# A change to a kernel

A Trainium2 kernel in raw Bass. Each change is traced through the code before it is run; then its result is given, and at the end why.

## The inputs

From the reference program:

~~~python
kernel_name = 'mk_audio_tower_d2_tok_audfeat512_r4_128af0'
~~~

The reference program's inputs, by name, type and shape:

~~~text
x: float32 [64, 125, 128]
L0_tok_Wl: float32 [124, 128]
L0_tok_bl: float32 [124]
L0_tok_bias: float32 [128]
L0_tok_Wc: float32 [512, 128, 31]
L0_tok_bc: float32 [512]
L0_tok_W2: float32 [128, 512]
L0_tok_b2: float32 [128]
L0_attn_wq: complex64 [8, 16, 16]
L0_attn_wk: complex64 [8, 16, 16]
L0_attn_wv: complex64 [8, 16, 16]
L0_attn_w1: complex64 [128, 128]
L0_attn_w2: complex64 [128, 128]
L0_attn_gn_scale: float32 [128]
L0_attn_gn_bias: float32 [128]
L0_ffn_Wg: float32 [128, 8]
L0_ffn_W1: float32 [8, 128, 512]
L0_ffn_b1: float32 [8, 512]
L0_ffn_W2: float32 [8, 512, 128]
L0_ffn_b2: float32 [8, 128]
L1_attn_Wq: float32 [128, 512]
L1_attn_Wkv: float32 [128, 1024]
L1_attn_Wo: float32 [512, 128]
L1_attn_mu: float32 [2, 8, 64]
L1_attn_gamma: float32 [128]
L1_attn_beta: float32 [128]
L1_ffn_gate_w: float32 [128, 16]
L1_ffn_gate_b: float32 [16]
L1_ffn_shared_w1: float32 [128, 192]
L1_ffn_shared_b1: float32 [192]
L1_ffn_shared_w2: float32 [96, 128]
L1_ffn_shared_b2: float32 [128]
L1_ffn_shared_act: float32 [5]
L1_ffn_expert_w1: float32 [16, 128, 192]
L1_ffn_expert_b1: float32 [16, 192]
L1_ffn_expert_w2: float32 [16, 96, 128]
L1_ffn_expert_b2: float32 [16, 128]
L1_ffn_expert_act: float32 [16, 5]
~~~

## The kernel

This version passes the check below. Parts that the changes do not touch are left out, as marked.

~~~python
import math
from contextlib import ExitStack
import numpy as np
import concourse.bass as bass
from concourse import mybir
F32 = mybir.dt.float32
F32R = mybir.dt.float32r
ALU = mybir.AluOpType
ACT = mybir.ActivationFunctionType
AX = mybir.AxisListType
NB, T, C = 64, 125, 128
KT, HK = 31, 4
HALF = (KT - 1) // 2
HID = 512
NO = HID // 128
S = T - KT + 1
SP = S + 1
GB = 4
NG = NB // GB
N = GB * SP
# ... lines 21 to 26 left out
E1, FI = 16, 96
# ... lines 28 to 41 left out
        def sb(name, shape, dt=F32):
            return ctx.enter_context(nc.sbuf_tensor("a_" + name, shape, dt))
        def pb(name):
            return ctx.enter_context(nc.psum_tensor("a_" + name, [128, 512], F32))
        def sem(name):
            signals.append(ctx.enter_context(nc.semaphore("a_" + name)))
            return signals[-1]
# ... lines 49 to 65 left out
        w2 = sb("w2", [128, NO, 128])
# ... lines 67 to 492 left out
class Layernorm:
    def __init__(self, nc, ctx, signals, name, ident, eps, p_t, p_x, rows=SP, tiles=GB):
        def sb(n, shape):
            return ctx.enter_context(nc.sbuf_tensor(f"{name}_{n}", shape, F32))
        def sem(n):
            signals.append(ctx.enter_context(nc.semaphore(f"{name}_{n}")))
            return signals[-1]
        self.nc, self.ident, self.eps, self.p_t, self.p_x, self.rows, self.tiles = nc, ident, eps, p_t, p_x, rows, tiles
        self.hg = sb("hg", [128, tiles * rows])
        self.stats = sb("stats", [rows, tiles, 6])
        self.mv = sb("mv", [rows, tiles, 2])
        self.var = sb("var", [rows, tiles])
        self.rstd = sb("rstd", [rows, tiles])
        self.power = sb("power", [rows, tiles])
        self.xn = sb("xn", [rows, tiles, 128])
        self.xT = sb("xT", [128, tiles * rows])
        self.s_hg, self.s_t1, self.s_stats, self.s_mv = sem("hg"), sem("to_rows"), sem("stats"), sem("mean_var")
        self.s_held = sem("dve_waits")
        self.s_var, self.s_rstd, self.s_xn, self.s_t2, self.s_xT = (
            sem("var_eps"), sem("rstd"), sem("xn"), sem("to_columns"), sem("xT"))
    def copy_in(self, dve, g, src, view=lambda ap: ap):
        dve.wait_ge(self.s_t1, g)
        self.nc.vector.tensor_copy(view(self.hg[:, :]), src).then_inc(self.s_hg, 1)
# ... lines 516 to 522 left out
    def statistics(self, dve, g, rows=None):
# ... lines 524 to 536 left out
    def inverse_root(self, pool, g):
        pool.wait_ge(self.s_var, g + 1)
        self.nc.gpsimd.tensor_tensor(self.rstd[:, :], self.var[:, :], self.power[:, :], ALU.pow).then_inc(self.s_rstd, 1)
    def normalise(self, dve, g):
        v = self.nc.vector
        dve.wait_ge(self.s_rstd, g + 1)
        dve.wait_ge(self.s_t2, g)
        for n in range(self.tiles):
            last = v.tensor_scalar(self.xn[:, n, :], self.p_t[0:self.rows, n * 128:(n + 1) * 128], self.mv[:, n, 0:1],
                                   self.rstd[:, n:n + 1], ALU.subtract, ALU.mult)
        last.then_inc(self.s_xn, 1)
# ... lines 548 to 553 left out
    def copy_out(self, act, g, to=None):
        act.wait_ge(self.s_t2, g + 1)
        self.nc.scalar.copy((self.xT if to is None else to)[:, :], self.p_x[:, 0:self.tiles * self.rows]).then_inc(self.s_xT, 1)
def phase_retention(nc, w, hT, ident):
    signals = []
    with ExitStack() as ctx:
        def sb(name, shape, dt=F32):
            return ctx.enter_context(nc.sbuf_tensor("b_" + name, shape, dt))
        def pb(name):
            return ctx.enter_context(nc.psum_tensor("b_" + name, [128, 512], F32))
        def sem(name):
            signals.append(ctx.enter_context(nc.semaphore("b_" + name)))
            return signals[-1]
# ... lines 567 to 573 left out
        w2 = sb("w2", [128, 128])
        gn = sb("gn", [128, 2])
        power = sb("power", [SP, GB * RH])
        xT = [sb(f"xT{i}", [128, N]) for i in range(2)]
        tq = [sb(f"tq{i}", [128, GB, 4, SP]) for i in range(2)]
        val = [sb(f"val{i}", [SP, GB, 2, NJ, 2, 2 * RD]) for i in range(2)]
        gate = [sb(f"gate{i}", [128, N]) for i in range(2)]
# ... lines 581 to 592 left out
        p_t, p_y = pb("p_t"), pb("p_y")
        p_p = [pb("p_p0"), pb("p_p1")]
        p_s = [pb(f"p_s{j}") for j in range(NJ)]
        ln = Layernorm(nc, ctx, signals, "b_ln", ident, LN_EPS, p_t, p_t)
        s_const, s_neg, s_fold, s_sw, s_zero = sem("const"), sem("negated"), sem("folded"), sem("score_w"), sem("zero")
# ... lines 598 to 604 left out
        NQ = 4
# ... lines 606 to 608 left out
        def groups(eng, body):
            body(0, 0)
            body(1, 1)
            with eng.Fori(1, NG // 2 - 1) as pair:
                body(2 * pair, 0)
                body(2 * pair + 1, 1)
            for g in range(NG - 2, NG + 2):
                body(g, g % 2)
# ... lines 617 to 625 left out
        def _(pe):
# ... lines 627 to 646 left out
            def combine(g, s, n):
                pe.wait_ge(s_sm, (g * GB + n + 1) * NJ)
                if n == 0 and exists(g - 1):
                    pe.wait_ge(s_yT, g)
                for i in range(4):
                    for j in range(NJ):
                        last = nc.tensor.matmul(p_y[32 * j:32 * j + 32, n * SP:(n + 1) * SP],
                                                val[s][:, n, i % 2, j, i // 2, :], sm[n % 2][:, j, i * SP:(i + 1) * SP],
                                                start=(i == 0), stop=(i == 3), skip_group_check=True)
                last.then_inc(s_y, 1)
# ... lines 657 to 698 left out
            def body(g, s):
                here, after = exists(g), exists(g + 1)
# ... lines 701 to 754 left out
            def body(g, s):
                if exists(g - 1):
                    act.wait_ge(s_y, g * GB)
                    if exists(g - 2):
                        act.wait_ge(s_ytok, g - 1)
                    nc.scalar.copy(y_T[:, :], p_y[:, 0:N]).then_inc(s_yT, 1)
                    act.wait_ge(s_yc, g)
                    nc.scalar.activation(ysq[:, :, :], yc[:, :, :], ACT.Square).then_inc(s_ysq, 1)
                if exists(g + 1):
                    copy_x(g + 1, 1 - s)
                if exists(g):
                    act.wait_ge(s_gate, g + 1)
                    if exists(g - 2):
                        act.wait_ge(s_prod, g - 1)
                    nc.scalar.activation(gate[s][:, :], p_p[0][:, 0:N], ACT.Silu).then_inc(s_gatec, 1)
                if exists(g + 1):
                    copy_projections(g + 1, 1 - s)
# ... lines 772 to 780 left out
            def body(g, s):
                if exists(g + 1):
                    ln.inverse_root(pool, g + 1)
                if exists(g - 1):
                    pool.wait_ge(s_yve, g)
                    nc.gpsimd.tensor_tensor(yrs[:, :], yve[:, :], power[:, :], ALU.pow).then_inc(s_yrs, 1)
            groups(pool, body)
        @block.vector
        def _(dve):
# ... lines 790 to 846 left out
            def body(g, s):
                here, after = exists(g), exists(g + 1)
# ... lines 849 to 874 left out
def phase_first_mixture(nc, w, hT, ident):
    N, ROWS, NG = WIDE, 128, NB * SP // WIDE
    signals = []
    with ExitStack() as ctx:
        def sb(name, shape, dt=F32):
            return ctx.enter_context(nc.sbuf_tensor("c_" + name, shape, dt))
        def pb(name):
            return ctx.enter_context(nc.psum_tensor("c_" + name, [128, 512], F32))
        def sem(name):
            signals.append(ctx.enter_context(nc.semaphore("c_" + name)))
            return signals[-1]
        NQ = E0 * NF
        SLOTS, LAG = 4, 6
# ... lines 888 to 891 left out
        w2 = sb("w2", [128, NQ, 128])
        b1 = sb("b1", [128, NQ])
# ... lines 894 to 898 left out
        x_hi = [sb(f"x_hi{i}", [128, N], F32R) for i in range(2)]
# ... lines 900 to 908 left out
        both = [sb(f"both{i}", [128, N]) for i in range(SLOTS)]
        p_h = [pb(f"p_h{i}") for i in range(SLOTS)]
        p_o = [pb(f"p_o{i}") for i in range(2)]
        p_t, p_b = pb("p_t"), pb("p_b")
        ln = Layernorm(nc, ctx, signals, "c_ln", ident, LN_EPS, p_t, p_t, rows=ROWS)
        s_const, s_w1in, s_w2in, s_w1hi, s_split = sem("const"), sem("w1_in"), sem("w2_in"), sem("w1_hi"), sem("w1_split")
        s_xhi, s_xlo, s_route, s_top, s_gap, s_odds, s_total, s_first, s_share = (
            sem("x_hi"), sem("x_lo"), sem("gate_logits"), sem("top"), sem("gap"), sem("odds"), sem("total"),
            sem("first_share"), sem("share"))
        s_bc, s_bcc = sem("share_rows"), sem("shares")
        s_up, s_sc, s_ge, s_bo, s_down = sem("up"), sem("scaled"), sem("gelu"), sem("both"), sem("down")
        s_h, s_set, s_b2, s_b2b = sem("h"), sem("set"), sem("b2_sum"), sem("b2_both")
        h_flat = hT[:, :, :].rearrange("p n s -> p (n s)")
        block = ctx.enter_context(nc.Block())
        def groups(eng, body):
            body(0, 0, False, True)
            with eng.Fori(0, NG // 2 - 1) as pair:
                body(2 * pair + 1, 1, True, True)
                body(2 * pair + 2, 0, True, True)
            body(NG - 1, 1, True, False)
# ... lines 929 to 936 left out
        def _(pe):
# ... lines 938 to 944 left out
            def spread(g):
# ... lines 946 to 954 left out
            def up(g, q, s):
# ... lines 956 to 960 left out
            def down(g, q, s):
                pe.wait_ge(s_bo, NQ * g + q + 1 + SLOTS)
                nc.tensor.matmul(p_o[s][:, 0:N], w2[:, q, :], both[q % SLOTS][:, :], start=(q == 0),
                                 stop=(q == NQ - 1)).then_inc(s_down, 1)
# ... lines 965 to 996 left out
        def _(act):
# ... lines 998 to 1005 left out
            def body(g, s, before, after):
                for q in range(NQ):
                    act.wait_ge(s_sc, NQ * g + q + 1 + SLOTS)
                    act.wait_ge(s_bo, NQ * g + q + 1)
                    nc.scalar.activation(hid[q % SLOTS][:, :, :], scaled[q % SLOTS][:, :, :], ACT.Gelu,
                                         bias=b1[:, q:q + 1]).then_inc(s_ge, 1)
                    if after:
                        if q == 12:
                            ln.copy_out(act, g + 1)
                        if q == 24:
                            copy_shares(g + 1, 1 - s)
# ... lines 1017 to 1020 left out
        def _(pool):
# ... lines 1022 to 1025 left out
            def exp_gap(g):
                pool.wait_ge(s_gap, g + 1)
                nc.gpsimd.tensor_tensor(odds[:, :], euler[:, :], gap[:, :], ALU.pow).then_inc(s_odds, 1)
            def body(g, s, before, after):
                for q in range(NQ):
                    pool.wait_ge(s_ge, NQ * g + q + 1 + SLOTS)
                    pool.wait_ge(s_down, NQ * g + q + 1)
                    nc.gpsimd.tensor_tensor(both[q % SLOTS][:, :], hid[q % SLOTS][:, 0, :], hid[q % SLOTS][:, 1, :],
                                            ALU.add).then_inc(s_bo, 1)
                    if after:
                        if q == 6:
                            ln.inverse_root(pool, g + 1)
                        if q == 17:
                            exp_gap(g + 1)
# ... lines 1040 to 1043 left out
        def _(dve):
# ... lines 1045 to 1070 left out
            def scale(g, q, s):
# ... lines 1072 to 1120 left out
def phase_attention(nc, w, hT, ident):
    signals = []
    with ExitStack() as ctx:
        def sb(name, shape, dt=F32):
            return ctx.enter_context(nc.sbuf_tensor("d_" + name, shape, dt))
        def pb(name, shape=(128, 512)):
            return ctx.enter_context(nc.psum_tensor("d_" + name, list(shape), F32))
        def sem(name):
            signals.append(ctx.enter_context(nc.semaphore("d_" + name)))
            return signals[-1]
# ... lines 1131 to 1133 left out
        NT = PB // 2
# ... lines 1135 to 1165 left out
        p_t, p_w, p_pt, p_v = pb("p_t"), pb("p_w"), pb("p_pt"), pb("p_v")
        ln1 = Layernorm(nc, ctx, signals, "d_ln1", ident, LN_EPS, p_t, p_t, rows=128, tiles=NT)
        ln2 = Layernorm(nc, ctx, signals, "d_ln2", ident, LN_EPS, p_w, p_w, rows=128, tiles=NT)
        s_const, s_set, s_proj, s_q, s_k, s_v = (
# ... lines 1170 to 1317 left out
        def _(act):
# ... lines 1319 to 1328 left out
            def key_squares(g, s, t):
# ... lines 1330 to 1333 left out
                for out in (k_sq[t][:, :, :, :, :], k_sq_hi[s][:, b, :, :, :]):
                    for k in range(KINDS):
                        last = nc.scalar.activation(out[:, :, :, k, :].rearrange("p b h j -> p (b h) j"),
                                                    kk[s][:, b, :, k, :].rearrange("p b h j -> p (b h) j"), ACT.Square,
                                                    scale=1.0 if k == 0 else 3.0 ** -0.5)
                last.then_inc(s_ksq, 1)
            def values_out(g, s):
                if exists(g - 2):
                    act.wait_ge(s_pv, NT * (g - 1))
                for t in range(NT):
                    act.wait_ge(s_proj, 10 * g + 9 + t)
                    nc.scalar.copy(val[s][:, t, :], p_p[t][:, :]).then_inc(s_v, 1)
# ... lines 1346 to 1350 left out
            def relu(g, t):
                act.wait_ge(s_s, NT * g + t + 1)
                ps = p_s[:, :, :].rearrange("p b (h k j) -> p (b h) k j", h=NHP, k=KINDS)
                nc.scalar.activation(r0[t][:, :, :, :].rearrange("p b h j -> p (b h) j"), ps[:, :, 0, :], ACT.Relu,
                                     scale=-1.0).then_inc(s_r0, 1)
            def exp(g, t):
                act.wait_ge(s_shift, NT * g + t + 1)
                nc.scalar.activation(dist[t][:, :, :, :], dist[t][:, :, :, :], ACT.Exp, scale=-SCALE).then_inc(s_exp, 1)
            def probs_out(g, t):
# ... lines 1360 to 1363 left out
                nc.scalar.copy(probT[:, :, :], p_pt[:, :].rearrange("p (h i) -> p h i", h=NHP)).then_inc(s_ptc, 1)
# ... lines 1365 to 1404 left out
            act.wait_ge(s_set, 4)
# ... lines 1406 to 1413 left out
        def _(pool):
            nc.gpsimd.memset(ln1.power[:, :], -0.5).then_inc(s_set, 1)
            nc.gpsimd.memset(ln2.power[:, :], -0.5).then_inc(s_set, 1)
            for q in q_bd:
                nc.gpsimd.memset(q[:, :, :, :], 0.0).then_inc(s_set, 1)
            pool.wait_ge(s_set, 4)
            ln1.inverse_root(pool, 0)
            ln1.inverse_root(pool, 1)
            def body(g, s):
                if exists(g + 2):
                    ln1.inverse_root(pool, g + 2)
                if exists(g - 1):
                    ln2.inverse_root(pool, g - 1)
            steps(pool, body)
        @block.vector
        def _(dve):
# ... lines 1430 to 1443 left out
            def distances(g, t):
# ... lines 1445 to 1447 left out
                v.scalar_tensor_tensor(flat(dist[t][:, :, :, :]), ps[:, :, 1, :], -1.0, flat(r0[t][:, :, :, :]),
                                       ALU.mult, ALU.min).then_inc(s_dist, 1)
            def shift(g, t):
# ... lines 1451 to 1456 left out
                v.scalar_tensor_tensor(flat(dist[t][:, :, :, :]), flat(dist[t][:, :, :, :]), 0.0, rowwise(d_low[t][:, :, :]),
                                       ALU.max, ALU.subtract).then_inc(s_shift, 1)
            def probabilities(g, t):
                i = NT * g + t
                dve.wait_ge(s_exp, i + 1)
                v.tensor_reduce(p_sum[t][:, :, :], dist[t][:, :, :, :], AX.X, ALU.add).then_inc(s_sum, 1)
                dve.wait_ge(s_sum, i + 1)
                v.reciprocal(p_inv[t][:, :, :], p_sum[t][:, :, :]).then_inc(s_inv, 1)
# ... lines 1465 to 1470 left out
            def residual(g, s):
# ... lines 1472 to 1475 left out
                v.tensor_tensor(ln2.hg[:, :], p_w[:, 0:M], x_res[s][:, :], ALU.add).then_inc(ln2.s_hg, 1)
            def low_k(g, s, t):
# ... lines 1478 to 1480 left out
                v.tensor_tensor(k_sq_lo[s][:, b, :, :, :].rearrange(flat_k), k_sq[t][:, :, :, :, :].rearrange(flat_k),
                                k_sq_hi[s][:, b, :, :, :].rearrange(flat_k).bitcast(F32), ALU.subtract).then_inc(s_lo, 1)
            def keep(g, s):
# ... lines 1484 to 1486 left out
                v.tensor_copy(x_res[s][:, :], ln1.xT[:, :]).then_inc(s_res, 1)
            def store_h(g):
                dve.wait_ge(ln2.s_t2, g + 1)
                v.tensor_scalar(y2[:, :], p_w[:, 0:M], gb[:, 0:1], gb[:, 1:2], ALU.mult, ALU.add).then_inc(s_y2, 1)
                dve.wait_ge(s_y2, g + 1)
                at = columns(g)
                v.tensor_tensor(at, by_position(y2[:, :]), at, ALU.add).then_inc(s_h, 1)
# ... lines 1494 to 1534 left out
            dve.wait_ge(s_const, CONST)
# ... lines 1536 to 1546 left out
def phase_second_mixture(nc, w, hT, ident, out):
    N, ROWS, NG = WIDE, 128, NB * SP // WIDE
    WN, WS = WIDE // 32, 32
    signals = []
    with ExitStack() as ctx:
        def sb(name, shape, dt=F32):
            return ctx.enter_context(nc.sbuf_tensor("e_" + name, shape, dt))
        def pb(name):
            return ctx.enter_context(nc.psum_tensor("e_" + name, [128, 512], F32))
        def sem(name):
            signals.append(ctx.enter_context(nc.semaphore("e_" + name)))
            return signals[-1]
        NE = E1 + 1
        NT = E1 * FI // 128 + 1
        rows_of = [128] * (NT - 1) + [FI]
        LAG = 4
# ... lines 1563 to 1568 stand in the diff
        w2 = sb("w2", [128, NT, 128])
        b1 = sb("b1", [128, 2, NT])
        b2 = sb("b2", [NE, 128])
# ... lines 1572 to 1585 stand in the diff
        logit = sb("logit", [ROWS, GB, E1])
        top = sb("top", [ROWS, GB, 8])
        want1 = sb("want1", [ROWS, GB, 8])
        want2 = sb("want2", [ROWS, GB, 8])
        less1 = sb("less1", [ROWS, GB, E1])
        less2 = sb("less2", [ROWS, GB, E1])
        hot1 = sb("hot1", [ROWS, GB, E1])
        hot2 = sb("hot2", [ROWS, GB, E1])
        part1 = sb("part1", [ROWS, GB, E1])
        part2 = sb("part2", [ROWS, GB, E1])
        cw = sb("cw", [ROWS, GB, E1])
        gap = sb("gap", [ROWS, GB])
        odds = sb("odds", [ROWS, GB])
# ... lines 1599 to 1609 stand in the diff
        o_col = sb("o_col", [128, N])
        o_tok = [sb(f"o_tok{i}", [ROWS, GB, C]) for i in range(2)]
        p_g, p_u, p_c = [[pb(f"p_{k}{i}") for i in range(2)] for k in "guc"]
        p_o, p_t = pb("p_o"), pb("p_t")
        ln = Layernorm(nc, ctx, signals, "e_ln", ident, LN_EPS, p_t, p_t, rows=ROWS)
# ... lines 1615 to 1629 stand in the diff
        def tokens(g):
            r, nb = g // (NB // WN), g % (NB // WN)
# ... lines 1632 to 1658 stand in the diff
                    sp.dma_start(dst.rearrange("n s c -> s n c"), o_tok[s][b * WS:b * WS + count, :, :])\
                        .then_inc(s_out[s], 16)
            for g in range(NG):
                store(g, g % 2)
            for s in range(2):
                sp.wait_ge(s_out[s], 16 * PARTS * (NG // 2))
# ... lines 1665 to 1672 stand in the diff
                    last = nc.tensor.matmul(p_t[0:ROWS, n * E1:(n + 1) * E1], ln.xT[:, n * ROWS:(n + 1) * ROWS], wg[:, :],
                                            start=True, stop=True, skip_group_check=True)
                last.then_inc(s_route, 1)
            def turn_weights(g):
                pe.wait_ge(s_cw, g + 1)
                for n in range(GB):
                    last = nc.tensor.transpose(p_t[0:E1, n * ROWS:(n + 1) * ROWS], cw[:, n, :], ident[0:ROWS, 0:ROWS])
# ... lines 1680 to 1711 stand in the diff
                for e in range(NT):
# ... lines 1713 to 1727 stand in the diff
                        if e == 7:
                            route(g + 1)
                        if e == 10:
                            pe.wait_ge(s_logit, g + 2)
# ... lines 1732 to 1814 stand in the diff
            nc.gpsimd.memset(euler[:, :], math.e).then_inc(s_set, 1)
# ... lines 1816 to 1850 stand in the diff
            def held(eng=dve):
                eng.sem_inc(ln.s_held, 1)
            def choose(g):
                dve.wait_ge(s_route, g + 1)
                v.tensor_tensor(logit[:, :, :], p_t[0:ROWS, 0:GB * E1].rearrange("s (n e) -> s n e", n=GB),
                                gate_b[:, :].unsqueeze(1).to_broadcast([ROWS, GB, E1]), ALU.add).then_inc(s_logit, 1)
# ... lines 1857 to 1862 left out
                v.tensor_tensor(gap[:, :], top[:, :, 1], top[:, :, 0], ALU.subtract).then_inc(s_gap, 1)
# ... lines 1864 to 1874 left out
            def weigh(g):
                wide = [ROWS, GB, E1]
                dve.wait_ge(s_odds, g + 1)
                v.tensor_scalar(total[:, :], odds[:, :], 1.0, None, ALU.add).then_inc(s_total, 1)
                dve.wait_ge(s_total, g + 1)
                v.reciprocal(share[:, 0, :], total[:, :]).then_inc(s_first, 1)
                dve.wait_ge(s_first, g + 1)
                v.tensor_tensor(share[:, 1, :], share[:, 0, :], odds[:, :], ALU.mult).then_inc(s_share, 1)
                dve.wait_ge(s_share, g + 1)
                dve.wait_ge(s_hot, g + 1)
                v.tensor_tensor(part1[:, :, :], hot1[:, :, :], share[:, 0, :].unsqueeze(2).to_broadcast(wide), ALU.mult)
                v.tensor_tensor(part2[:, :, :], hot2[:, :, :], share[:, 1, :].unsqueeze(2).to_broadcast(wide), ALU.mult)\
                    .then_inc(s_parts, 1)
# ... lines 1888 to 1943 stand in the diff
            for i, part in enumerate((slice(0, NT // 2), slice(NT // 2, NT))):
                v.tensor_copy(w1_hi[:, part, :, :], w1[:, part, :, :]).then_inc(s_w1hi, 1)
# ... lines 1946 to 1981 stand in the diff
    d = {}
    X = f(x["x"])
    d["xT"] = f(X.transpose(2, 0, 1))
# ... lines 1985 to 1989 left out
    turns = 2.0 * np.pi * np.arange(T)[:, None] * np.arange(1, NFQ + 1)[None, :] / T
    waves = np.ones((T, NF2))
    waves[:, 1::2], waves[:, 2::2] = np.cos(turns), np.sin(turns)
    d["dft_t"] = f(waves.astype(np.float32))
# ... lines 1994 to 1997 left out
    back = waves[0:SP].T * (2.0 / T)
# ... lines 1999 to 2033 left out
    d["q_rows"] = f(np.broadcast_to(np.repeat([-0.5, -1.5], 64).astype(np.float32), (128, 128)))
    stacked = {n: np.concatenate([x["L1_ffn_expert_" + n], np.asarray(x["L1_ffn_shared_" + n])[None]])
               for n in ("w1", "b1", "w2", "b2", "act")}
    d["eWg"], d["egb"] = f(x["L1_ffn_gate_w"]), f(x["L1_ffn_gate_b"])
    tiles = E1 * FI // 128 + 1
    def hidden_rows(a):
        flat = a.reshape(-1, *a.shape[2:])
        flat = np.concatenate([flat, np.zeros((tiles * 128 - len(flat), *flat.shape[1:]), a.dtype)])
        return flat.reshape(tiles, 128, *flat.shape[1:]).swapaxes(0, 1)
    units = stacked["w1"].reshape(E1 + 1, C, FI, 2).transpose(0, 2, 3, 1)
    d["eW1"] = f(hidden_rows(units).transpose(3, 1, 2, 0))
    d["eb1"] = f(hidden_rows(stacked["b1"].reshape(E1 + 1, FI, 2)).transpose(0, 2, 1))
# ... lines 2046 to 2054 stand in the diff
    with nc.sbuf_tensor("hT", [C, NB, SP], F32) as hT, nc.sbuf_tensor("identity", [128, 128], F32) as ident:
        phase_token_mixer(nc, w, hT, ident)
        phase_retention(nc, w, hT, ident)
        phase_first_mixture(nc, w, hT, ident)
# ... lines 2059 to 2071 left out
~~~

## The check

Each version is built for the chip and then run in the instruction-level simulator with its race detector on. The run must end, and the outputs must be finite and agree with the reference within bounds. A version can fail by a data race, a semaphore race, a deadlock, NaN or inf, wrong values, a read of memory that it has not written, or a refusal by the build. The simulator fills memory that was never written with NaN and refuses most reads of bytes that still belong to an earlier tile. The race detector takes semaphore waits and drains, with what follows from them, as order. Queue order serves between TensorE's matmuls and transposes, except in the row-tile case below; on another engine it does not order a compute instruction's write after an earlier compute instruction's read, whatever the distance. It also counts as data races, when nothing orders them, two engines on one PSUM bank and 32-partition quadrant, reads included; two matmuls from different row tiles of one tiling mode into one bank and quadrant; and two Pool instructions in which different Q7 cores both read or both write the same 16 partitions, the cores being counted from each operand's start partition. A wait on an engine's compute instruction covers its earlier compute instructions. Most reads of SBUF or PSUM bytes last written under another tensor's name are refused, padding included.

## Change 1, to the kernel above

~~~diff
--- before.py
+++ after.py
@@ -1563,6 +1563,8 @@
         RING = 4
         FAR = 3.0e38
         PARTS = ROWS // WS
+        CR, LO = 48, 32
+        SMALLEST = 2.0 ** -40
         w1 = sb("w1", [128, NT, 2, 128])
         w1_hi = sb("w1_hi", [128, NT, 2, 128], F32R)
         w1_lo = sb("w1_lo", [128, NT, 2, 128], F32R)
@@ -1572,14 +1574,24 @@
         wg = sb("wg", [128, E1])
         gate_b = sb("gate_b", [ROWS, E1])
         par = sb("par", [128, 5, NT])
+        exp_par = sb("exp_par", [E1, 2])
         scale_e = sb("scale_e", [E1, 1])
+        tiny_e = sb("tiny_e", [E1, 1])
+        inv_e = sb("inv_e", [E1, 1])
+        inv_shared = sb("inv_shared", [128, 1])
+        tiny = sb("tiny", [128, NT])
+        slope = sb("slope", [128, NT])
+        slope_b = sb("slope_b", [128, NT])
+        shared_scale = sb("shared_scale", [128, 1])
+        lift = sb("lift", [128, NT])
+        mean_rstd = sb("mean_rstd", [ROWS, GB])
         raw_abs = sb("raw_abs", [128, 2, NT])
         raw_exp = sb("raw_exp", [128, 2, NT])
         raw_pos = sb("raw_pos", [128, 2, NT])
         clamp = sb("clamp", [128, 2, NT])
         clamp_neg = sb("clamp_neg", [128, 2, NT])
-        sel = sb("sel", [E1, NT - 1, 128])
-        sel_r = sb("sel_r", [E1, NT - 1, 128], F32R)
+        sel = sb("sel", [CR, NT - 1, 128])
+        sel_r = sb("sel_r", [CR, NT - 1, 128], F32R)
         euler = sb("euler", [ROWS, GB])
         x_hi = [sb(f"x_hi{i}", [128, N], F32R) for i in range(2)]
         x_lo = [sb(f"x_lo{i}", [128, N], F32R) for i in range(2)]
@@ -1599,11 +1611,9 @@
         total = sb("total", [ROWS, GB])
         share = sb("share", [ROWS, 2, GB])
         cwT = sb("cwT", [NE, N])
-        c_hi = [sb(f"c_hi{i}", [E1, N], F32R) for i in range(2)]
-        c_lo = [sb(f"c_lo{i}", [E1, N], F32R) for i in range(2)]
+        c_both = [sb(f"c_both{i}", [CR, N], F32R) for i in range(2)]
         gate = [sb(f"gate{i}", [128, N]) for i in range(RING)]
         up = [sb(f"up{i}", [128, N]) for i in range(RING)]
-        sig = [sb(f"sig{i}", [128, N]) for i in range(RING)]
         swish = [sb(f"swish{i}", [128, N]) for i in range(RING)]
         upw = [sb(f"upw{i}", [128, N]) for i in range(RING)]
         act_t = [sb(f"act_t{i}", [128, N]) for i in range(RING)]
@@ -1615,15 +1625,15 @@
         s_const, s_w1in, s_w1hi, s_split, s_set, s_sel = (
             sem("const"), sem("w1_in"), sem("w1_hi"), sem("w1_split"), sem("set"), sem("sel"))
         s_par, s_clamp, s_clipup = sem("par"), sem("clamp"), sem("clipped_up")
+        s_nmr, s_ready, s_slope = sem("mean_rstd"), sem("scales"), sem("slope")
         s_xhi, s_xlo, s_route, s_logit, s_top, s_want, s_gap, s_less, s_hot, s_odds = (
             sem("x_hi"), sem("x_lo"), sem("gate_logits"), sem("logit"), sem("top"), sem("want"), sem("gap"), sem("less"),
             sem("hot"), sem("odds"))
         s_total, s_first, s_share, s_parts, s_cw, s_cwt, s_cwT, s_chi, s_clo = (
             sem("total"), sem("first_share"), sem("share"), sem("parts"), sem("cw"), sem("cwT_made"), sem("cwT"),
             sem("c_hi"), sem("c_lo"))
-        s_mm, s_lin, s_clip, s_sig, s_sw, s_upw, s_act, s_down = (
-            sem("up_products"), sem("biased"), sem("clipped"), sem("sigmoid"), sem("swish"), sem("weighted_up"),
-            sem("activated"), sem("down"))
+        s_mm, s_clip, s_sw, s_upw, s_act, s_down = (
+            sem("up_products"), sem("clipped_gate"), sem("swish"), sem("weighted_up"), sem("activated"), sem("down"))
         s_ocol, s_ot, s_otok = sem("out_columns"), sem("out_rows"), sem("out_tokens")
         s_out = [sem("stored0"), sem("stored1")]
         block = ctx.enter_context(nc.Block())
@@ -1632,27 +1642,20 @@
             return hT[:, nb * WN:(nb + 1) * WN, r * WS:(r + 1) * WS]
         def as_tokens(ap):
             return ap.rearrange("p (n s) -> p n s", n=WN)
-        def groups(eng, body):
-            for g in range(NG):
-                body(g, g % 2, g > 0, g < NG - 1)
-        def slot(s, e):
-            return (s * NT + e) % 2
-        def ring(s, e):
-            return (s * NT + e) % RING
-        def back(s, e):
-            return 2 if s == 0 and e < 2 else RING
+        def step(g, e):
+            return NT * g + e
         @block.sync
         def _(sp):
             for dst, src in ((wg[:, :], w["eWg"]), (b1[:, :, :], w["eb1"]), (b2[:, :], w["eb2"]),
                              (gate_b[:, :], w["egb"].partition_broadcast(ROWS)), (w2[:, :, :], w["eW2"]),
                              (par[:, :, :], w["epar"]), (sel[:, :, :], w["sel"])):
                 sp.dma_start(dst, src).then_inc(s_const, 16)
-            sp.dma_start(scale_e[:, :], w["escale"]).then_inc(s_const, 16)
+            sp.dma_start(exp_par[:, :], w["escale"]).then_inc(s_const, 16)
             sp.dma_start(w1[:, :, :, :], w["eW1"]).then_inc(s_w1in, 16)
             def store(g, s):
                 r, nb = g // (NB // WN), g % (NB // WN)
                 count = min(WS, S - r * WS)
-                sp.wait_ge(s_otok, g + 2)
+                sp.wait_ge(s_otok, g + 1)
                 for b in range(PARTS):
                     first = nb * WN + b
                     dst = out[first:first + PARTS * (GB - 1) + 1:PARTS, r * WS:r * WS + count, :]
@@ -1665,8 +1668,6 @@
         CONST = 16 * 8
         @block.tensor
         def _(pe):
-            pe.sem_inc(s_down, RING)
-            pe.sem_inc(s_ot, 1)
             def route(g):
                 pe.wait_ge(ln.s_xT, g + 1)
                 for n in range(GB):
@@ -1680,32 +1681,36 @@
                 last.then_inc(s_cwt, 1)
             def turn_out(g):
                 pe.wait_ge(s_ocol, g + 1)
+                if g >= 1:
+                    pe.wait_ge(s_otok, g)
                 for n in range(GB):
                     last = nc.tensor.transpose(p_t[0:ROWS, n * 128:(n + 1) * 128], o_col[:, n * ROWS:(n + 1) * ROWS],
                                                ident[:, :])
                 last.then_inc(s_ot, 1)
             def ups(g, s, e):
-                k, rows = slot(s, e), rows_of[e]
-                pe.wait_ge(s_lin, NT * g + e + 1)
-                for j, bank in enumerate((p_g[k], p_u[k])):
+                k, rows = step(g, e), rows_of[e]
+                if k >= 2:
+                    pe.wait_ge(s_clipup, k - 1)
+                for j, bank in enumerate((p_g[k % 2], p_u[k % 2])):
                     o = bank[0:rows, 0:N]
                     nc.tensor.matmul(o, w1_hi[:, e, j, 0:rows], x_hi[s][:, :], start=True, stop=False)
                     nc.tensor.matmul(o, w1_hi[:, e, j, 0:rows], x_lo[s][:, :], start=False, stop=False)
                     last = nc.tensor.matmul(o, w1_lo[:, e, j, 0:rows], x_hi[s][:, :], start=False, stop=True)
                 if e < NT - 1:
-                    pe.wait_ge(s_upw, NT * g + e + 1)
-                    o = p_c[k][:, 0:N]
-                    nc.tensor.matmul(o, sel_r[:, e, :], c_hi[s][:, :], start=True, stop=False)
-                    last = nc.tensor.matmul(o, sel_r[:, e, :], c_lo[s][:, :], start=False, stop=True)
+                    if k >= 2:
+                        pe.wait_ge(s_upw, k - 1)
+                    last = nc.tensor.matmul(p_c[k % 2][:, 0:N], sel_r[:, e, :], c_both[s][:, :], start=True, stop=True)
                 last.then_inc(s_mm, 1)
-            def down(g, s, e):
+            def down(g, e):
+                k = step(g, e)
                 if e == 0:
-                    pe.wait_ge(s_ocol, g)
+                    if g > 0:
+                        pe.wait_ge(s_ocol, g)
                     pe.wait_ge(s_cwT, g + 1)
                     nc.tensor.matmul(p_o[:, 0:N], b2[:, :], cwT[:, :], start=True, stop=False)
-                pe.wait_ge(s_act, NT * g + e + 1 + RING)
-                nc.tensor.matmul(p_o[:, 0:N], w2[0:rows_of[e], e, :], act_t[ring(s, e)][0:rows_of[e], :], start=False, stop=e == NT - 1)\
-                    .then_inc(s_down, 1)
+                pe.wait_ge(s_act, k + 1)
+                nc.tensor.matmul(p_o[:, 0:N], w2[0:rows_of[e], e, :], act_t[k % RING][0:rows_of[e], :], start=False,
+                                 stop=e == NT - 1).then_inc(s_down, 1)
             def body(g, s, before, after):
                 pe.wait_ge(s_xlo, g + 1)
                 pe.wait_ge(s_clo, g + 1)
@@ -1713,15 +1718,15 @@
                     ups(g, s, e)
                     if e < LAG:
                         if before:
-                            down(g - 1, 1 - s, NT - LAG + e)
+                            down(g - 1, NT - LAG + e)
                     elif e > LAG:
                         if e == LAG + 1:
-                            down(g, s, 0)
-                        down(g, s, e - LAG)
+                            down(g, 0)
+                        down(g, e - LAG)
                     if after:
                         if e == 1:
                             if before:
-                                pe.wait_ge(s_otok, g)
+                                pe.wait_ge(s_otok, g - 1)
                             ln.to_rows(pe, g + 1)
                         if e == 5:
                             ln.to_columns(pe, g + 1)
@@ -1732,83 +1737,88 @@
                             turn_weights(g + 1)
                     if e == NT - 1 and before:
                         if after:
-                            pe.wait_ge(s_cwT, g + 2)
+                            pe.wait_ge(s_chi, g + 2)
+                            pe.wait_ge(s_clo, g + 2)
                         turn_out(g - 1)
             ln.to_rows(pe, 0)
             ln.to_columns(pe, 0)
             pe.wait_ge(s_const, CONST)
             route(0)
             turn_weights(0)
-            pe.wait_ge(s_cwT, 1)
             pe.wait_ge(s_split, 2)
             pe.wait_ge(s_sel, 1)
-            groups(pe, body)
+            for g in range(NG):
+                body(g, g % 2, g > 0, g < NG - 1)
             for e in range(NT - LAG, NT):
-                down(NG - 1, 1, e)
+                down(NG - 1, e)
             turn_out(NG - 1)
         @block.scalar
         def _(act):
-            act.sem_inc(s_lin, 2)
-            act.sem_inc(s_otok, 1)
             def turn_copy(g):
                 act.wait_ge(s_cwt, g + 1)
-                if not (isinstance(g, int) and g == 0):
-                    act.wait_ge(s_down, NT * (g - 1) + 1 + RING)
-                act.wait_ge(s_clo, g)
+                if g >= 1:
+                    act.wait_ge(s_down, step(g - 1, 0) + 1)
                 nc.scalar.copy(cwT[0:E1, :], p_t[0:E1, 0:N]).then_inc(s_cwT, 1)
-            def rows_out(g, s):
-                act.wait_ge(s_ot, g + 2)
+                act.wait_ge(s_ready, 2)
                 if g >= 2:
-                    act.wait_ge(s_out[s], 16 * PARTS * (g // 2))
-                nc.scalar.copy(o_tok[s][:, :, :], p_t[0:ROWS, :].rearrange("s (n c) -> s n c", n=GB)).then_inc(s_otok, 1)
-            def high_x(g, s):
+                    act.wait_ge(s_mm, step(g - 1, 0))
+                nc.scalar.activation(c_both[g % 2][0:E1, :], p_t[0:E1, 0:N], ACT.Copy, scale=scale_e[:, :]).then_inc(s_chi, 1)
+            def rows_out(g):
+                act.wait_ge(s_ot, g + 1)
+                if g >= 2:
+                    act.wait_ge(s_out[g % 2], 16 * PARTS * (g // 2))
+                nc.scalar.copy(o_tok[g % 2][:, :, :], p_t[0:ROWS, :].rearrange("s (n c) -> s n c", n=GB)).then_inc(s_otok, 1)
+            def high_x(g):
                 act.wait_ge(ln.s_xT, g + 1)
-                if not (isinstance(g, int) and g < 2):
-                    act.wait_ge(s_mm, NT * (g - 1))
-                nc.scalar.copy(x_hi[s][:, :], ln.xT[:, :]).then_inc(s_xhi, 1)
+                if g >= 2:
+                    act.wait_ge(s_mm, step(g - 1, 0))
+                nc.scalar.copy(x_hi[g % 2][:, :], ln.xT[:, :]).then_inc(s_xhi, 1)
             def copy_in(g):
                 act.wait_ge(ln.s_t1, g)
                 nc.scalar.copy(as_tokens(ln.hg[:, :]), tokens(g)).then_inc(ln.s_hg, 1)
-            def linear(g, s, e):
-                k, r, rows = slot(s, e), ring(s, e), rows_of[e]
-                act.wait_ge(s_mm, NT * g + e + 1)
-                act.wait_ge(s_act, NT * g + e + 1 + RING - back(s, e))
-                nc.scalar.activation(gate[r][0:rows, :], p_g[k][0:rows, 0:N], ACT.Identity, bias=b1[0:rows, 0, e:e + 1])
-                nc.scalar.activation(up[r][0:rows, :], p_u[k][0:rows, 0:N], ACT.Identity, bias=b1[0:rows, 1, e:e + 1])\
-                    .then_inc(s_lin, 1)
-            def sigmoid(g, s, e):
-                k, rows = ring(s, e), rows_of[e]
-                act.wait_ge(s_clip, NT * g + e + 1)
-                nc.scalar.activation(sig[k][0:rows, :], gate[k][0:rows, :], ACT.Sigmoid, scale=par[0:rows, 0, e:e + 1]).then_inc(s_sig, 1)
-            def body(g, s, before, after):
-                for e in range(NT):
-                    linear(g, s, e)
-                    if e > 0:
-                        sigmoid(g, s, e - 1)
-                    elif before:
-                        sigmoid(g - 1, 1 - s, NT - 1)
-                    if e == 0 and after:
-                        copy_in(g + 1)
-                    if e == 5 and after:
-                        ln.copy_out(act, g + 1)
-                        high_x(g + 1, 1 - s)
-                    if e == NT - 1 and before:
-                        rows_out(g - 1, 1 - s)
-                    if e == 10 and after:
-                        turn_copy(g + 1)
+            def normalise(g):
+                act.wait_ge(s_nmr, g + 1)
+                act.wait_ge(ln.s_t2, g)
+                for n in range(GB):
+                    last = nc.scalar.activation(ln.xn[:, n, :], p_t[0:ROWS, n * 128:(n + 1) * 128], ACT.Identity,
+                                                bias=mean_rstd[:, n:n + 1], scale=ln.rstd[:, n:n + 1])
+                last.then_inc(ln.s_xn, 1)
+            def silu(g, e):
+                k, rows = step(g, e), rows_of[e]
+                act.wait_ge(s_clip, k + 1)
+                if k >= RING:
+                    act.wait_ge(s_act, k + 1 - RING)
+                nc.scalar.activation(swish[k % RING][0:rows, :], gate[k % RING][0:rows, :], ACT.Silu,
+                                     bias=slope_b[0:rows, e:e + 1], scale=slope[0:rows, e:e + 1]).then_inc(s_sw, 1)
+            normalise(0)
             ln.copy_out(act, 0)
-            high_x(0, 0)
+            high_x(0)
             act.wait_ge(s_const, CONST)
             nc.scalar.activation(raw_abs[:, :, :], par[:, 3:5, :], ACT.Abs).then_inc(s_par, 1)
             act.wait_ge(s_par, 1)
             nc.scalar.activation(raw_exp[:, :, :], raw_abs[:, :, :], ACT.Exp, scale=-1.0).then_inc(s_par, 1)
             act.wait_ge(s_par, 2)
             nc.scalar.activation(raw_abs[:, :, :], raw_exp[:, :, :], ACT.Ln, bias=1.0).then_inc(s_par, 1)
-            act.wait_ge(s_set, 5)
+            act.wait_ge(s_set, 7)
             turn_copy(0)
-            groups(act, body)
-            sigmoid(NG - 1, 1, NT - 1)
-            rows_out(NG - 1, 1)
+            act.wait_ge(s_clamp, 4)
+            for g in range(NG):
+                before, after = g > 0, g < NG - 1
+                for e in range(NT):
+                    silu(g, e)
+                    if after:
+                        if e == 0:
+                            copy_in(g + 1)
+                        if e == 3:
+                            normalise(g + 1)
+                        if e == 5:
+                            ln.copy_out(act, g + 1)
+                            high_x(g + 1)
+                        if e == 10:
+                            turn_copy(g + 1)
+                    if e == NT - 1 and before:
+                        rows_out(g - 1)
+            rows_out(NG - 1)
         @block.gpsimd
         def _(pool):
             nc.gpsimd.memset(ln.power[:, :], -0.5).then_inc(s_set, 1)
@@ -1816,35 +1826,33 @@
             nc.gpsimd.memset(want1[:, :, :], FAR).then_inc(s_set, 1)
             nc.gpsimd.memset(want2[:, :, :], FAR).then_inc(s_set, 1)
             nc.gpsimd.memset(cwT[:, :], 1.0).then_inc(s_set, 1)
-            pool.wait_ge(s_set, 5)
-            def swish_of(g, s, e):
-                r, rows = ring(s, e), rows_of[e]
-                pool.wait_ge(s_sig, NT * g + e + 1)
-                pool.wait_ge(s_act, NT * g + e + 1 + RING - back(s, e))
-                nc.gpsimd.tensor_tensor(swish[r][0:rows, :], gate[r][0:rows, :], sig[r][0:rows, :], ALU.mult).then_inc(s_sw, 1)
+            for c in c_both:
+                nc.gpsimd.memset(c[:, :].bitcast(F32), 0.0).then_inc(s_set, 1)
+            pool.wait_ge(s_set, 7)
+            def combine(g, e):
+                k, rows = step(g, e), rows_of[e]
+                pool.wait_ge(s_sw, k + 1)
+                pool.wait_ge(s_upw, k + 1)
+                if k >= RING:
+                    pool.wait_ge(s_down, k + 1 - RING)
+                nc.gpsimd.tensor_tensor(act_t[k % RING][0:rows, :], upw[k % RING][0:rows, :], swish[k % RING][0:rows, :],
+                                        ALU.mult).then_inc(s_act, 1)
             def exp_gap(g):
                 pool.wait_ge(s_gap, g + 1)
                 nc.gpsimd.tensor_tensor(odds[:, :], euler[:, :], gap[:, :], ALU.pow).then_inc(s_odds, 1)
-            def body(g, s, before, after):
+            ln.inverse_root(pool, 0)
+            exp_gap(0)
+            for g in range(NG):
                 for e in range(NT):
-                    if e > 0:
-                        swish_of(g, s, e - 1)
-                    elif before:
-                        swish_of(g - 1, 1 - s, NT - 1)
-                    if after:
+                    combine(g, e)
+                    if g < NG - 1:
                         if e == 1:
                             ln.inverse_root(pool, g + 1)
                         if e == 7:
                             exp_gap(g + 1)
-            ln.inverse_root(pool, 0)
-            exp_gap(0)
-            groups(pool, body)
-            swish_of(NG - 1, 1, NT - 1)
         @block.vector
         def _(dve):
             v = nc.vector
-            dve.sem_inc(s_upw, 2)
-            dve.sem_inc(s_act, RING)
             def low_x(g, s):
                 dve.wait_ge(s_xhi, g + 1)
                 v.tensor_tensor(x_lo[s][:, :], ln.xT[:, :], x_hi[s][:, :].bitcast(F32), ALU.subtract).then_inc(s_xlo, 1)
@@ -1888,56 +1896,73 @@
                 dve.wait_ge(s_parts, g + 1)
                 dve.wait_ge(s_cwt, g)
                 v.tensor_tensor(cw[:, :, :], part1[:, :, :], part2[:, :, :], ALU.add).then_inc(s_cw, 1)
-            def split_weights(g, s):
-                dve.wait_ge(s_cwT, g + 1)
-                v.tensor_scalar(c_hi[s][:, :], cwT[0:E1, :], scale_e[:, :], None, ALU.mult).then_inc(s_chi, 1)
+            def split_weights(g):
                 dve.wait_ge(s_chi, g + 1)
-                v.scalar_tensor_tensor(c_lo[s][:, :], cwT[0:E1, :], scale_e[:, :], c_hi[s][:, :].bitcast(F32), ALU.mult,
+                c = c_both[g % 2]
+                v.scalar_tensor_tensor(c[LO:LO + E1, :], p_t[0:E1, 0:N], scale_e[:, :], c[0:E1, :].bitcast(F32), ALU.mult,
                                        ALU.subtract).then_inc(s_clo, 1)
-            def clip(g, s, e):
-                r, rows = ring(s, e), rows_of[e]
-                dve.wait_ge(s_lin, NT * g + e + 3)
-                v.tensor_scalar(gate[r][0:rows, :], gate[r][0:rows, :], clamp[0:rows, 0, e:e + 1],
+            def clip(g, e):
+                k, rows = step(g, e), rows_of[e]
+                dve.wait_ge(s_mm, k + 1)
+                if k >= RING:
+                    dve.wait_ge(s_sw, k + 1 - RING)
+                v.tensor_scalar(gate[k % RING][0:rows, :], p_g[k % 2][0:rows, 0:N], clamp[0:rows, 0, e:e + 1],
                                 clamp_neg[0:rows, 0, e:e + 1], ALU.min, ALU.max).then_inc(s_clip, 1)
-                v.tensor_scalar(up[r][0:rows, :], up[r][0:rows, :], clamp_neg[0:rows, 1, e:e + 1], None, ALU.max)\
-                    .then_inc(s_clipup, 1)
-            def weigh_up(g, s, e):
-                k, r, rows = slot(s, e), ring(s, e), rows_of[e]
-                dve.wait_ge(s_clipup, NT * g + e + 1)
+                v.tensor_scalar(up[k % RING][0:rows, :], p_u[k % 2][0:rows, 0:N], clamp[0:rows, 1, e:e + 1],
+                                clamp_neg[0:rows, 1, e:e + 1], ALU.min, ALU.max).then_inc(s_clipup, 1)
+            def weigh_up(g, e):
+                k, rows = step(g, e), rows_of[e]
+                dve.wait_ge(s_clipup, k + 1)
+                if k >= RING:
+                    dve.wait_ge(s_act, k + 1 - RING)
                 if e < NT - 1:
-                    v.scalar_tensor_tensor(upw[r][0:rows, :], up[r][0:rows, :], clamp[0:rows, 1, e:e + 1],
-                                           p_c[k][0:rows, 0:N], ALU.min, ALU.mult).then_inc(s_upw, 1)
+                    v.scalar_tensor_tensor(upw[k % RING][0:rows, :], up[k % RING][0:rows, :], lift[0:rows, e:e + 1],
+                                           p_c[k % 2][0:rows, 0:N], ALU.add, ALU.mult).then_inc(s_upw, 1)
                 else:
-                    v.tensor_scalar(upw[r][0:rows, :], up[r][0:rows, :], clamp[0:rows, 1, e:e + 1], par[0:rows, 1, e:e + 1],
-                                    ALU.min, ALU.mult).then_inc(s_upw, 1)
-            def combine(g, s, e):
-                r, rows = ring(s, e), rows_of[e]
-                dve.wait_ge(s_sw, NT * g + e + 1)
-                dve.wait_ge(s_upw, NT * g + e + 3)
-                dve.wait_ge(s_down, NT * g + e + 1 + RING - back(s, e))
-                v.tensor_tensor(act_t[r][0:rows, :], upw[r][0:rows, :], swish[r][0:rows, :], ALU.mult).then_inc(s_act, 1)
+                    v.tensor_scalar(upw[k % RING][0:rows, :], up[k % RING][0:rows, :], lift[0:rows, e:e + 1],
+                                    shared_scale[0:rows, :], ALU.add, ALU.mult).then_inc(s_upw, 1)
+            def negative_mean(g):
+                dve.wait_ge(ln.s_rstd, g + 1)
+                v.scalar_tensor_tensor(mean_rstd[:, :], ln.mv[:, :, 0], -1.0, ln.rstd[:, :], ALU.mult, ALU.mult)\
+                    .then_inc(s_nmr, 1)
             def finish(g):
-                dve.wait_ge(s_down, NT * (g + 1) + RING)
-                dve.wait_ge(s_ot, g + 1)
+                dve.wait_ge(s_down, NT * (g + 1))
+                if g >= 1:
+                    dve.wait_ge(s_ot, g)
                 v.tensor_tensor(as_tokens(o_col[:, :]), as_tokens(p_o[:, 0:N]), tokens(g), ALU.add).then_inc(s_ocol, 1)
             ln.copy_in(dve, 0, tokens(0), as_tokens)
             ln.statistics(dve, 0)
-            ln.normalise(dve, 0)
+            negative_mean(0)
             low_x(0, 0)
             dve.wait_ge(s_const, CONST)
             dve.wait_ge(s_set, 5)
             choose(0)
-            v.tensor_scalar(raw_pos[:, :, :], par[:, 3:5, :], 0.0, None, ALU.max).then_inc(s_clamp, 1)
+            v.tensor_scalar(raw_pos[:, :, :], par[:, 3:5, :], 0.0, None, ALU.max)
+            v.scalar_tensor_tensor(tiny[:, :], par[:, 0, :], -1.0, par[:, 0, :], ALU.mult, ALU.max)
+            v.scalar_tensor_tensor(tiny_e[:, :], exp_par[:, 0:1], -1.0, exp_par[:, 0:1], ALU.mult, ALU.max)\
+                .then_inc(s_clamp, 1)
             v.tensor_copy(sel_r[:, :, :], sel[:, :, :]).then_inc(s_sel, 1)
             dve.wait_ge(s_clamp, 1)
+            v.tensor_scalar(tiny[:, :], tiny[:, :], SMALLEST, SMALLEST, ALU.is_lt, ALU.mult)
+            v.tensor_scalar(tiny_e[:, :], tiny_e[:, :], SMALLEST, SMALLEST, ALU.is_lt, ALU.mult).then_inc(s_ready, 1)
+            dve.wait_ge(s_ready, 1)
+            v.tensor_tensor(slope[:, :], par[:, 0, :], tiny[:, :], ALU.add)
+            v.tensor_tensor(tiny_e[:, :], exp_par[:, 0:1], tiny_e[:, :], ALU.add).then_inc(s_slope, 1)
+            dve.wait_ge(s_slope, 1)
+            v.reciprocal(inv_e[:, :], tiny_e[:, :])
+            v.reciprocal(inv_shared[:, :], slope[:, NT - 1:NT]).then_inc(s_slope, 1)
+            dve.wait_ge(s_slope, 2)
+            v.tensor_tensor(scale_e[:, :], exp_par[:, 1:2], inv_e[:, :], ALU.mult).then_inc(s_ready, 1)
+            v.tensor_tensor(shared_scale[:, :], par[:, 1, NT - 1:NT], inv_shared[:, :], ALU.mult)
+            v.tensor_tensor(slope_b[:, :], slope[:, :], b1[:, 0, :], ALU.mult)
+            v.tensor_tensor(lift[:, :], b1[:, 1, :], par[:, 2, :], ALU.add)
             dve.wait_ge(s_par, 3)
             v.tensor_tensor(clamp[:, :, :], raw_pos[:, :, :], raw_abs[:, :, :], ALU.add).then_inc(s_clamp, 1)
             dve.wait_ge(s_clamp, 2)
-            v.tensor_scalar(clamp_neg[:, :, :], clamp[:, :, :], -1.0, None, ALU.mult)
-            v.tensor_tensor(b1[:, 1, :], b1[:, 1, :], par[:, 2, :], ALU.add).then_inc(s_clamp, 1)
+            v.scalar_tensor_tensor(clamp_neg[:, :, :], clamp[:, :, :], -1.0, b1[:, :, :], ALU.mult, ALU.subtract)\
+                .then_inc(s_clamp, 1)
             dve.wait_ge(s_clamp, 3)
-            v.tensor_tensor(clamp[:, 1, :], clamp[:, 1, :], par[:, 2, :], ALU.add)
-            v.tensor_tensor(clamp_neg[:, 1, :], clamp_neg[:, 1, :], par[:, 2, :], ALU.add).then_inc(s_clamp, 1)
+            v.tensor_tensor(clamp[:, :, :], clamp[:, :, :], b1[:, :, :], ALU.subtract).then_inc(s_clamp, 1)
             weigh(0)
             dve.wait_ge(s_w1in, 16)
             dve.wait_ge(s_clamp, 4)
@@ -1946,36 +1971,27 @@
                 dve.wait_ge(s_w1hi, i + 1)
                 v.tensor_tensor(w1_lo[:, part, :, :], w1[:, part, :, :], w1_hi[:, part, :, :].bitcast(F32), ALU.subtract)\
                     .then_inc(s_split, 1)
-            split_weights(0, 0)
-            def body(g, s, before, after):
+            split_weights(0)
+            for g in range(NG):
+                before, after = g > 0, g < NG - 1
                 for e in range(NT):
-                    early = back(s, e) < RING
-                    if early and before:
-                        combine(g - 1, 1 - s, NT - 2 + e)
-                    clip(g, s, e)
-                    weigh_up(g, s, e)
-                    if e > 1:
-                        combine(g, s, e - 2)
-                    elif before and not early:
-                        combine(g - 1, 1 - s, NT - 2 + e)
-                    if e == 3 and before:
+                    clip(g, e)
+                    weigh_up(g, e)
+                    if e == 5 and before:
                         finish(g - 1)
                     if after:
                         if e == 1:
                             ln.statistics(dve, g + 1)
-                        if e == 3:
-                            ln.normalise(dve, g + 1)
+                        if e == 2:
+                            negative_mean(g + 1)
                         if e == 6:
-                            low_x(g + 1, 1 - s)
+                            low_x(g + 1, 1 - g % 2)
                         if e == 7:
                             choose(g + 1)
                         if e == 8:
                             weigh(g + 1)
                         if e == 11:
-                            split_weights(g + 1, 1 - s)
-            groups(dve, body)
-            combine(NG - 1, 1, NT - 2)
-            combine(NG - 1, 1, NT - 1)
+                            split_weights(g + 1)
             finish(NG - 1)
 def layouts(x):
     f = lambda a: np.ascontiguousarray(np.asarray(a))
@@ -2046,9 +2062,10 @@
     d["eW2"] = f(hidden_rows(stacked["w2"]))
     d["eb2"] = f(stacked["b2"])
     d["epar"] = f(hidden_rows(np.broadcast_to(stacked["act"][:, None, :], (E1 + 1, FI, 5))).transpose(0, 2, 1))
-    d["escale"] = f(stacked["act"][:E1, 1:2])
+    d["escale"] = f(stacked["act"][:E1, 0:2])
     owner = np.arange(E1 * FI).reshape(tiles - 1, 128) // FI
-    d["sel"] = (owner[None] == np.arange(E1)[:, None, None]).astype(np.float32)
+    spread = (owner[None] == np.arange(E1)[:, None, None]).astype(np.float32)
+    d["sel"] = f(np.concatenate([spread, np.zeros_like(spread), spread]))
     d["mask"] = f(np.tile(np.where((pos >= 0) & (pos < T), 0.0, MASKED).astype(np.float32), (1, HK)))
     return d
 def build(nc, w, out):
~~~

### Trace

1. Hunks in order.
- Constants `CR, LO = 48, 32` and `SMALLEST`.
- New SBUF: `exp_par`, `tiny*`, `inv_*`, `slope*`, `lift`, `shared_scale`, `mean_rstd`. `sel` and `sel_r` grow to 48 partitions. `c_both` replaces `c_hi`/`c_lo`; `sig` goes.
- Semaphores: `s_nmr`, `s_ready`, `s_slope` added; `s_lin`, `s_sig` gone; the pre-increments are removed.
- SP: `exp_par` load, and `store` waits one less.
- PE: new counts, and one K=48 product into `p_c`.
- ACT: `normalise`, `silu`, and two reads of `p_t` in `turn_copy`.
- Pool: two more memsets, and `combine` replaces the swish product.
- DVE: clips from PSUM, `split_weights` from `p_t`, a parameter chain, `negative_mean`.
- Layouts: `escale` [16,2], `sel` concatenated to 48 rows.

2. Sizes. NT = 16·96/128+1 = 13, so e runs 0..12, and k = 13g+e. WIDE is not printed; `p_t` holds GB·128 = 512 columns, so N ≤ 512 and one bank. `p_g, p_u, p_c` take six banks, `p_o, p_t` two. SBUF: four `sig` and two net `c` tiles vanish, and the additions are small.

3. Are all new parameters written before use? There are seven listed DMAs plus `exp_par`: 8·16 = CONST. The DVE chain: `raw_pos`, `tiny`, `tiny_e` (s_clamp 1); threshold (s_ready 1); `slope`, `tiny_e` (s_slope 1); reciprocals (s_slope 2); `scale_e` (s_ready 2). Each reader sits behind the matching wait. The in-place `clamp` subtraction waits `s_clamp` 3, after `clamp_neg` has read it. ACT's `wait_ge(s_clamp, 4)` covers `slope_b`, issued earlier on DVE.

4. Is the algebra the same? Old: g·sigmoid(a·g), with g the clipped biased gate. New: gate clipped to ±c−b, then Silu(a·gate+a·b) = a·g·sigmoid(a·g), divided by a through `scale_e` = par1/a, or `shared_scale` on tile 12. Up: clip(u, ±c−b)+b+par2, which equals the old clip(u+b, ±c)+par2. `clamp_neg` = −clamp−b1 is formed before `clamp` loses b1. A slope below 2^-40 gets 2^-40 added, so padding rows give finite reciprocals. Equal.

5. `c_both`. Pool zeroes all 48 rows (s_set 6, 7); ACT waits 7, writes rows 0..15, and increments `s_chi`; DVE waits that and writes rows 32..47. Rows 16..31 stay zero, and `sel` rows are spread, zero, spread, so one product gives hi+lo. Reuse at g: ACT waits `s_mm` ≥ 13(g−1), so all of group g−2's ups have finished, and DVE inherits this through `s_chi`. Operands of the DVE instruction: one PSUM tensor, one SBUF tensor and a pointer scalar, all starting in quadrant 0, with the output in quadrant 1. The hang condition in the Trainium skill's VectorE page needs two SBUF tensor inputs in different quadrants; here there is one SBUF tensor. Does the memset through `bitcast(F32)` upset a build check on F32R operands? The Trainium skill does not say; this stays a small open doubt.

6. Bank `p_t`, the busiest. In body g: `to_rows(g+1)` at e=1 writes; DVE statistics read; Pool's root follows; `negative_mean` waits `s_rstd`; ACT `normalise` waits `s_nmr`, so DVE has left the bank. `to_columns` at e=5 must follow `s_xn` (its lines are left out). `copy_out` reads, then `route` waits `ln.s_xT`. `choose` reads; PE waits `s_logit` g+2 at e=10 before `turn_weights`. ACT reads twice, then DVE `split_weights` waits `s_chi`, which follows both ACT reads. Next write: `turn_out(g-1)` at e=12 waits `s_chi` and `s_clo` g+2. Then `to_rows` in body g+1 waits `s_otok` ≥ g, which is `rows_out(g-1)` done.
For g=0 there is no turn_out; `to_rows(1)` follows the body's `s_clo` ≥ 1. For g=1, `s_otok` ≥ 0 is empty, but `s_clo` ≥ 2 at the body's head closes it. In the last group, `turn_out(NG-2)` follows `s_clo` ≥ NG and waits `s_otok` ≥ NG−2, and `turn_out(NG-1)` waits `s_otok` ≥ NG−1. No two engines meet there.

7. Rings of four. `clip(k)` writes `gate`, having waited `s_sw` k−3. It writes `up[k%4]` with no wait naming `weigh_up(k-4)`, on the same engine: an unordered write after a read? `s_mm` k+1 comes from `ups(k)`, which waited `s_upw` ≥ k−1 (`weigh_up(k-2)` done). At e=12 that wait is skipped, but `ups(k-1)` waited `s_upw` ≥ k−2 on the same queue. Closed both ways. `upw` and `swish` wait `s_act` k−3; `act_t` waits `s_down` k−3. PSUM: `s_clipup` ≥ k−1 means `clip(k-2)` finished with `p_g` and `p_u`.

8. Layernorm reuse. Statistics for g+1 rewrite `mv` after `negative_mean(g)` read it on DVE. They come after `s_t1` of g+2, and PE passed `s_xn` of g+1 earlier, which ACT raised after `s_nmr`. The same chain protects `rstd` and `mean_rstd`. `xT`: PE passed `s_xlo` g+1 before `to_columns(g+1)`, so `high_x` and `low_x` had read it.

9. Deadlock. `combine(g,4)` needs `s_down` 13g+1, i.e. `down(g,0)`, issued at PE e=5 after `ups(g,5)`. That needs `weigh_up(g,3)`, which needs only `s_act` 13g. `down(g,0)` needs `s_ocol` g: DVE `finish(g-1)` after `weigh_up(g,5)`, needing `combine(g,1)` and `s_down` 13g, the latter issued by PE at e=3. No cycle.
`combine(g,1)` needs `down(g-1,10)`, issued at PE e=1 before `to_rows`; then `inverse_root`, and DVE's wait at e=2 resolves.
`exp_gap` on Pool at e=7 needs `choose` (DVE e=7), which needs `route` (PE e=7), which needs `copy_out` (ACT e=5). DVE `weigh` at e=8 needs `odds`, and its `weigh_up(8)` needs `combine(4)`, already issued.
ACT at e=10 waits `s_cwt`, PE e=10 needs `s_cw` from DVE e=8; DVE e=11 waits `s_chi`. All forward.
Prologue: ACT `turn_copy(0)` waits `s_ready` 2, raised before DVE's `s_par` wait, and ACT gives its three `s_par` before `turn_copy`. Free.

10. Output. `store(g)` waits `s_otok` g+1, matching the removed pre-increment. `rows_out(g)` waits `s_out` 64·(g//2) for g ≥ 2, the stores into that slot so far. `finish(g)` waits `s_ot` ≥ g, so `turn_out(g-1)` has read `o_col`; `down(g,0)` waits `s_ocol` g before overwriting `p_o`. `cwT`: ACT waits `s_down` 13(g−1)+1, behind the `b2` product.

11. Operands. Pool touches SBUF only, start partition 0 on all three operands, so cores stay within their own partitions. `DVE wait_ge(s_set, 5)` with seven increments from one in-order engine has one meaning. ACTIVATE takes [P,1] pointer scale and bias, as the ScalarE page of the Trainium skill states.

12. Weighing. No printed line leaves an access open; the residue is the F32 memset under an F32R product and the left-out Layernorm lines. The riskiest new access is DVE's read of `p_t` in `split_weights`, closed by `pe.wait_ge(s_clo, g + 2)` before `turn_out` and by `s_chi` before the read. The forecast is that it passes.

Verdict before the run: it passes the check (chance of passing: 77 in 100).

### Result

The version passed the check. It also gave the right result on a Trainium2 chip.

## Why change 1 passed

A near version failed with a data race:

~~~text
PsumBankConflict: PSUM bank conflict (core 0): PE WRITE(e_p_t) and the earlier Activation READ(e_p_t) both use PSUM bank 7, partitions 0-31, and nothing orders them: the earlier instruction is Activation instruction #2081 and engine PE is only synchronized with Activation instructions through #2080.
Prior Instruction I-14625 : ACT TensorCopy wait:S[e_stored0]>=320 out=[dt.float32@e_o_tok0_set:[[512, 128], [1, 512]]] in=[dt.float32@e_p_t_set:[[512, 128], [1, 512]]]  update:S[e_out_tokens]++1
[cut]
~~~

From that version to this one:

~~~diff
--- before.py
+++ after.py
@@ -1682,4 +1682,6 @@
             def turn_out(g):
                 pe.wait_ge(s_ocol, g + 1)
+                if g >= 1:
+                    pe.wait_ge(s_otok, g)
                 for n in range(GB):
                     last = nc.tensor.transpose(p_t[0:ROWS, n * 128:(n + 1) * 128], o_col[:, n * ROWS:(n + 1) * ROWS],
~~~

The place most easily broken is bank `p_t` at the end of the last group. ACT issues `silu(NG-1,12)` and then `rows_out(NG-2)`, which reads `p_t`; PE's `turn_out(NG-1)` then writes it. The wait `pe.wait_ge(s_ocol, g + 1)` reaches back through `finish`, `s_down`, `s_act` and `s_sw` to `silu(NG-1,12)` and stops one ACT instruction short of the read. The added `pe.wait_ge(s_otok, g)` is NG−1 there and is met only when `rows_out(NG-2)` ends.

The near version lacked exactly that line. Its message names an ACT read of `e_p_t` into `e_o_tok0`, waiting 320 = 64·5, so `rows_out(10)`, with PE synchronized through the instruction before it. The PE write is likely `turn_out(11)`, with NG likely 12 (`WIDE` is not printed). In earlier groups `pe.wait_ge(s_otok, g - 1)` before `to_rows` does this work, but it stands under `if after`.

The kernel before the change needed no such line: ACT ran `rows_out` before its last `sigmoid`, so the chain through `s_sig` covered it.

The rule, that two engines may not meet unordered in one bank and quadrant, is in the message and the PSUM skill page.

The trace in hindsight. Step 6 decided it: "`turn_out(NG-1)` waits `s_otok` ≥ NG−1" is the line whose absence failed the near version, though step 12 ranked the `split_weights` read as riskier.

Step 9 is false in a detail: `weigh_up(g,3)` "needs only `s_act` 13g". It also waits `s_clipup` 13g+4, hence `clip(g,3)` with `s_mm` 13g+4 and `s_sw` 13g. The conclusion stands, since those come from `ups(g,3)` and from earlier `silu` steps.

Steps 6 and 8 rested on left-out Layernorm lines for the `s_xn` wait. The pass settles for the check both open doubts of step 12, the F32 memset under an F32R product and those lines; the chip run gave the right result too.

To carry over. When a change moves work between engines or reorders an engine's last instructions, follow each shared PSUM bank's last read through the final trip, where waits under `if after` are absent, and check that the next writer's wait covers that read and not just the instruction before it.
